# A change to a kernel

A Trainium2 kernel in raw Bass. Each change is traced through the code before it is run; then its result is given, and at the end why.

## The inputs

From the reference program:

~~~python
kernel_name = 'mk_cond_seq_d2_seqx_r4_045e4b'
~~~

The reference program's inputs, by name, type and shape:

~~~text
x: float32 [32, 256, 256]
cond_256: float32 [32, 64]
L0_cond_norm_w: float32 [256, 64]
L0_cond_up_w: float32 [2048, 256]
L0_cond_down_w: float32 [256, 1024]
L1_cond_Wd: float32 [128, 256]
L1_cond_bd: float32 [128]
L1_cond_Wu: float32 [256, 128]
L1_cond_bu: float32 [256]
L1_cond_Wdd: float32 [32768, 64]
L1_cond_bdd: float32 [32768]
L1_cond_Wdu: float32 [32768, 64]
L1_cond_bdu: float32 [32768]
~~~

## The kernel

This version passes the check below. Parts that the changes do not touch are left out, as marked.

~~~python
from contextlib import ExitStack
import concourse.bass as bass
from concourse import mybir
F32 = mybir.dt.float32
F16 = mybir.dt.float16
BF16 = mybir.dt.bfloat16
I32 = mybir.dt.int32
ALU = mybir.AluOpType
ACT = mybir.ActivationFunctionType
AX = mybir.AxisListType
P = 128
B, S, D = 32, 256, 256
C = 64
FF = 1024
BN = 128
TPB = S // P
NT = B * TPB
KD = D // P
JF = FF // P
NC = FF // 512
DELTA_SCALE = 0.1
RMS_EPS = 1e-6
QUANT_EPS = 1e-5
QMAX = 127.0
ROUND = 1.5 * 2.0 ** 23
RSQRT_GUESS = float(0x5F3759DF)
GCH = 16
BCH = 8
CHUNK = GCH * P
NGC = P // GCH
NBK = P // BCH
NGEN = 2 * NGC
GENERATED = 2 * NGEN
POOL_COLS = 1152
POOL_PIECES = 4
U_SCALE = 256.0
W_SCALE = 256.0
C_SCALE = 16.0
A_SCALE = 256.0
XT_SLOTS = 2
XN_SLOTS = 4
QT_SLOTS = 3
AM_SLOTS = 8
X1_SLOTS = 20
X1N_SLOTS = 4
X1T_SLOTS = 3
AD_SLOTS = 3
OUT_SLOTS = 3
N_SMALL = 6
N_NEWTON = 11
IDLE_FIRST = 8
IDLE_SECOND = 9
LAST_T = NT - 1
LAST_B = B - 1
LAST_ORDER = (1, 0)
HALF = FF // 2
PIECE = HALF // 2
DOWN = 3
def adapter_step(b):
    return max(2 * b + 7, NGEN + 5 + (4 * b + 2) // 3)
ADAPT = [adapter_step(b) for b in range(B)]
def adapter_splits(s):
    return [b for b in range(B) if (min(ADAPT[b] - 2, NT - 4 + b - (B - 4)) if b < LAST_B else NT - 2) == s]
def scales(s):
    return [b for b in range(1, B) if max(2 * b - 2, 1) == s]
def chunk(s, lag):
    return [s - 2 - lag] if 0 <= s - 2 - lag < NGEN else []
def sequences(s, lead):
    return [b for b in range(B) if ADAPT[b] - lead == s]
def outputs(s):
    return sequences(s, -1)
def split_tiles(s):
    return [t for t in range(NT) if max(ADAPT[t // TPB] - 4 + t % TPB, t + DOWN) == s]
def after(engine, semaphore, count):
    if count > 0:
        engine.wait_ge(semaphore, count)
def build(nc, xT, xn, condT, norm_wT, up_wT, down_wT, WdT, bd, WuT, bu, WddT, bddT, WduT, bduT, out):
    with ExitStack() as ctx:
        def sb(name, shape, dt):
            return ctx.enter_context(nc.sbuf_tensor(name, shape, dt))
        def sem(name):
            return ctx.enter_context(nc.semaphore(name))
# ... lines 83 to 116 left out
        qT = sb("qT", [P, QT_SLOTS, JF, P], BF16)
        x1 = sb("x1", [P, X1_SLOTS, D], F32)
        raw_down = x1[:, 0:JF].rearrange("p s d -> p (s d)")
        x1n = sb("x1n", [P, X1N_SLOTS, 2, D], F16)
        x1T = sb("x1T", [P, X1T_SLOTS, 2 * KD, TPB, P], F16)
        ad_hi = sb("ad_hi", [P, AD_SLOTS, 2, 256], F16)
# ... lines 123 to 133 left out
        bank = [ctx.enter_context(nc.psum_tensor(f"bank{i}", [P, 512], F32)) for i in range(8)]
# ... lines 135 to 144 left out
        qT_ps = [bank[0], bank[1], bank[2], bank[3]]
        x61_ps, x62_ps, x63_hi_ps, x63_lo_ps = bank[0], bank[1], bank[2], bank[3]
        last_mid_ps = [bank[1], bank[0]]
        last_out_ps = [bank[3], bank[2]]
# ... lines 149 to 188 left out
        qn_done = sem("qn_done")
        last_q_done = sem("last_q_done")
        last_qn_done = sem("last_qn_done")
        turn = sem("turn")
        qT_done = [sem(f"qT_done{i}") for i in range(QT_SLOTS)]
        y_full = sem("y_full")
        x1_done = sem("x1_done")
        x1_hi_done = sem("x1_hi_done")
        x1_lo_done = sem("x1_lo_done")
        x1T_done = [sem(f"x1T_done{i}") for i in range(X1N_SLOTS)]
        ad_hi_done = sem("ad_hi_done")
        ad_done = sem("ad_done")
        mid_full = sem("mid_full")
        relu_done = sem("relu_done")
        last_mid_hi_done = sem("last_mid_hi_done")
        last_mid_done = sem("last_mid_done")
        ident_ready = sem("ident_ready")
        q_turned = sem("q_turned")
        qT_a_done = sem("qT_a_done")
        qT_v_done = sem("qT_v_done")
        low60_done = sem("low60_done")
        x_turned = sem("x_turned")
        x61T_done = sem("x61T_done")
        x62T_done = sem("x62T_done")
        x63T_hi_done = sem("x63T_hi_done")
        x63T_lo_done = sem("x63T_lo_done")
        stored_last = sem("stored_last")
        mid_done = sem("mid_done")
        o_full = sem("o_full")
        outb_done = sem("outb_done")
        out_done = sem("out_done")
        stored = [sem(f"stored{i}") for i in range(OUT_SLOTS)]
        def up_part(part, c, k):
            return part[:, c, k].rearrange("p v f -> p (v f)")
        def slot_count(n, slots):
            return 16 * (n // slots + 1)
        def ad_views(b, w):
            src = adapt[:, w, b, :].rearrange("p (x h m) -> p h x m", h=2, x=NBK)
            hi, lo = (part[:, w].rearrange("p (h x m) -> p h x m", h=2, x=NBK) for part in ad_parts(b))
            return src, hi, lo
        def ad_parts(b):
            if b >= B - 2:
                return late_ad_hi[:, b - B + 2], late_ad_lo[:, b - B + 2]
            return ad_hi[:, b % AD_SLOTS], ad_lo[:, b % AD_SLOTS]
        def mids(b):
            return (late_mid, late_mid_hi, late_mid_lo) if b in (B - 3, LAST_B) else (mid[:], mid_hi[:], mid_lo[:])
        block = ctx.enter_context(nc.Block())
        @block.sync
        def _(sp):
            def load_x(b):
                after(sp, xs_done, b - XT_SLOTS + 1)
                sp.dma_start(xT_s[:, b % XT_SLOTS], xT[b]).then_inc(ld_xT[b % XT_SLOTS], 16)
                after(sp, x1_done, (b - XN_SLOTS + 1) * TPB)
                sp.dma_start(xn_s[:, b % XN_SLOTS], xn[b]).then_inc(ld_xn[b % XN_SLOTS], 16)
            def load_chunk(q):
                after(sp, w_lo_v, q - 1)
                after(sp, w_lo_p, q - 1)
                src, at = (WddT, q) if q < NGC else (WduT, q - NGC)
                sp.dma_start(stage[:, q % 2, :], src[:, at * CHUNK:(at + 1) * CHUNK]).then_inc(ld_stage[q % 2], 16)
            def transpose_q(t):
                sp.wait_ge(qn_done, t + 1)
                after(sp, y_full, t - QT_SLOTS + 1)
                sp.sem_inc(turn)
                sp.dma_start(qT[:, t % QT_SLOTS], qn[:, t % 2], transpose=True).then_inc(qT_done[t % QT_SLOTS], 16)
            def transpose_x1(t):
                if t < LAST_T - 3:
                    sp.wait_ge(x1_lo_done, t + 1)
                else:
                    sp.wait_ge(x1_hi_done, t + 1)
                    sp.wait_ge(low60_done, 1)
                after(sp, mid_full, t // TPB - X1T_SLOTS + 1)
                sp.sem_inc(turn)
                sp.dma_start(x1T[:, t // TPB % X1T_SLOTS, :, t % TPB], x1n[:, t % X1N_SLOTS].rearrange("p h d -> p (h d)"),
                             transpose=True).then_inc(x1T_done[t % X1N_SLOTS], 16)
            def store(b):
                sp.wait_ge(out_done, b + 1)
                sp.dma_start(out[b], out_s[:, b % OUT_SLOTS]).then_inc(stored[b % OUT_SLOTS], 16)
            def store_last():
                for n, i in enumerate(LAST_ORDER):
                    sp.wait_ge(out_done, LAST_B + 1 + n)
                    sp.dma_start(out[LAST_B, :, i], late_out[:, i]).then_inc(stored_last, 16)
            sp.dma_start(cond2[0:C, :], condT).then_inc(ld_cond, 16)
            load_x(0)
            for n in range(NC * KD):
                sp.dma_start(raw_up[:, n // KD, n % KD], up_wT[:, n // KD, n % KD]).then_inc(ld_up[n], 16)
            load_x(1)
            sp.dma_start(raw_down, down_wT).then_inc(ld_down, 16)
            load_chunk(0)
            load_x(2)
            for i, (w, b) in enumerate(((WdT, bddT), (WuT, bduT))):
# ... lines 279 to 282 left out
            load_chunk(1)
            for s in range(NT):
                for t in split_tiles(s - 1):
                    transpose_x1(t)
                if s >= 1:
                    transpose_q(s - 1)
                for b in sequences(s, -2):
                    store(b)
                if s % TPB == 0 and 2 < s // TPB + 2 < B:
# ... lines 292 to 298 left out
            store_last()
            sp.wait_ge(turn, 2 * NT - 4)
            for i in range(OUT_SLOTS):
                sp.wait_ge(stored[i], 16 * len(range(i, LAST_B, OUT_SLOTS)))
            sp.wait_ge(stored_last, 16 * TPB)
        @block.gpsimd
        def _(pool):
            nc.gpsimd.memset(threehalf[:], 1.5).then_inc(const_ready, 1)
            nc.gpsimd.memset(zero[:], 0.0).then_inc(const_ready, 1)
            nc.gpsimd.memset(cdiag_hi[:], 0.0).then_inc(const_ready, 1)
            nc.gpsimd.memset(cdiag_lo[:], 0.0).then_inc(const_ready, 1)
            nc.gpsimd.memset(ones[:], 1.0).then_inc(const_ready, 1)
            def low_part(q):
                pool.wait_ge(w_hi_p, q + 1)
                piece = POOL_COLS // POOL_PIECES
                for i in range(POOL_PIECES):
                    cols = slice(CHUNK - POOL_COLS + i * piece, CHUNK - POOL_COLS + (i + 1) * piece)
                    ins = nc.gpsimd.tensor_tensor(wsplit[:, q % 2, 1, cols], stage[:, q % 2, cols],
                                                  wsplit[:, q % 2, 0, cols], ALU.subtract)
                ins.then_inc(w_lo_p, 1)
            def rsqrt(b):
                nh, y, tmp = nwt[:, 1], nwt[:, 2], nwt[:, 3]
                pool.wait_ge(guess_done, b * 2 + 2)
                for n in range(3):
                    at = (b - 1) * N_NEWTON + 4 * n
                    if n:
                        pool.wait_ge(newton, at)
                    nc.gpsimd.tensor_tensor(tmp, y, y, ALU.mult).then_inc(newton, 1)
                    pool.wait_ge(newton, at + 1)
                    nc.gpsimd.tensor_tensor(tmp, tmp, nh, ALU.mult).then_inc(newton, 1)
                    pool.wait_ge(newton, at + 2)
                    nc.gpsimd.tensor_tensor(tmp, tmp, threehalf[:], ALU.add).then_inc(newton, 1)
                    pool.wait_ge(newton, at + 3)
                    if n < 2:
                        nc.gpsimd.tensor_tensor(y, y, tmp, ALU.mult).then_inc(newton, 1)
                    else:
                        after(pool, hid_done, (b - XN_SLOTS + 1) * TPB * NC)
                        nc.gpsimd.tensor_tensor(rms[:, b % XN_SLOTS], y, tmp, ALU.mult).then_inc(rms_done, 1)
            def dequantization(t):
                if t == 0:
                    pool.wait_ge(tern_ready, 1)
                pool.wait_ge(amax127_done, t + 1)
                a = amax[:, t % AM_SLOTS]
                nc.gpsimd.tensor_tensor(a[:, 3:4], a[:, 1:2], wsum[:, 1:2], ALU.mult).then_inc(deq_done, 1)
            def adapter_low(b):
                pool.wait_ge(ad_hi_done, b * 2 + 2)
                for w in range(2):
                    src, hi, lo = ad_views(b, w)
                    ins = nc.gpsimd.tensor_tensor(lo, src, hi, ALU.subtract)
                ins.then_inc(ad_done, 1)
            def identity():
                pool.wait_ge(const_ready, 5)
                for out_i in (ident, ident_b):
                    nc.gpsimd.affine_select(out_i[:], ones[:], [[-1, P]], ALU.is_equal, 0.0, base=0, channel_multiplier=1
                                            ).then_inc(ident_ready, 1)
            def residual_low_60():
                pool.wait_ge(x1_hi_done, LAST_T - 2)
                parts = x1n[:, (LAST_T - 3) % X1N_SLOTS]
                nc.gpsimd.tensor_tensor(parts[:, 1], x1[:, (LAST_T - 3) % X1_SLOTS], parts[:, 0], ALU.subtract
                                        ).then_inc(low60_done, 1)
            def output_bias_last():
                for i in LAST_ORDER:
                    pool.wait_ge(x1_done, LAST_T + i)
                    nc.gpsimd.tensor_tensor(late_out[:, i], x1[:, (LAST_T - 1 + i) % X1_SLOTS], bu_row[:], ALU.add
                                            ).then_inc(outb_done, 1)
            def output_bias(b):
                if b == 0:
                    pool.wait_ge(ld_small, 16 * N_SMALL)
                pool.wait_ge(x1_done, b * TPB + TPB)
                after(pool, stored[b % OUT_SLOTS], 16 * (b // OUT_SLOTS))
                for i in range(TPB):
                    nc.gpsimd.tensor_tensor(out_s[:, b % OUT_SLOTS, i], x1[:, (b * TPB + i) % X1_SLOTS], bu_row[:], ALU.add
                                            ).then_inc(outb_done, 1)
            def base_sum():
                pool.wait_ge(ld_small, 16 * N_SMALL)
                nc.gpsimd.tensor_scalar(bias_raw[:], bias_raw[:], DELTA_SCALE, None, ALU.mult).then_inc(base_ready, 1)
                pool.wait_ge(base_ready, 1)
                nc.gpsimd.tensor_tensor(base[:], base[:], bias_raw[:], ALU.add).then_inc(base_ready, 1)
                pool.wait_ge(base_ready, 2)
                nc.gpsimd.tensor_scalar(base[:], base[:], A_SCALE, None, ALU.mult).then_inc(base_ready, 1)
            def middle_low(b):
                pool.wait_ge(relu_done, b * 2 + 2)
                whole, hi, lo = mids(b)
                nc.gpsimd.tensor_tensor(lo, whole, hi, ALU.subtract).then_inc(mid_done, 1)
            for s in range(NT):
                if s == 0:
                    rsqrt(1)
                for b in sequences(s, -1):
                    middle_low(b)
                if s >= 2:
                    dequantization(s - 2)
                for b in sequences(s, 0):
                    output_bias(b)
                if s == 1:
                    base_sum()
                for q in chunk(s, 0):
                    low_part(q)
                for b in scales(s):
                    if b > 1:
                        rsqrt(b)
                for b in adapter_splits(s):
                    adapter_low(b)
                if s == NT - 4:
                    identity()
            dequantization(LAST_T - 1)
            residual_low_60()
            middle_low(B - 4)
            dequantization(LAST_T)
            output_bias(B - 3)
            output_bias(B - 2)
            middle_low(B - 3)
            output_bias_last()
            middle_low(B - 2)
        @block.scalar
        def _(act):
            def high_part(q):
                act.wait_ge(ld_stage[q % 2], slot_count(q, 2))
                after(act, gen_full, 2 * q - 2)
                first, rest = slice(CHUNK - POOL_COLS, CHUNK), slice(0, CHUNK - POOL_COLS)
                nc.scalar.activation(stage[:, q % 2, first], stage[:, q % 2, first], ACT.Copy, scale=W_SCALE
                                     ).then_inc(w_scaled, 1)
                nc.scalar.activation(wsplit[:, q % 2, 0, rest], stage[:, q % 2, rest], ACT.Copy, scale=W_SCALE
                                     ).then_inc(w_hi_v, 1)
                act.wait_ge(w_scaled, q + 1)
                nc.scalar.copy(wsplit[:, q % 2, 0, first], stage[:, q % 2, first]).then_inc(w_hi_p, 1)
            def scaled_high(b):
                act.wait_ge(scale_ready, 1)
                act.wait_ge(ld_xT[b % XT_SLOTS], slot_count(b, XT_SLOTS))
                after(act, u_full, (b - 1) * TPB * NC)
                for k in range(KD):
                    nc.scalar.activation(xs_hi[:, b % 2, k], xT_s[:, b % XT_SLOTS, k], ACT.Copy,
                                         scale=scaleT[:, k, b:b + 1]).then_inc(xs_hi_done, 1)
            def squares(b):
                after(act, sq_done, b * TPB)
                act.wait_ge(ld_xn[b % XN_SLOTS], slot_count(b, XN_SLOTS))
                after(act, ms_done, b - XN_SLOTS + 1)
                for i in range(TPB):
                    nc.scalar.activation(sq_junk[:, i], xn_s[:, b % XN_SLOTS, i], ACT.Square,
                                         accum_out=ssum[:, b % XN_SLOTS, i:i + 1]).then_inc(sq_done, 1)
            def gelu(t, c):
                if c == 0 and t % TPB == 0:
                    act.wait_ge(rms_done, t // TPB + 1)
                after(act, hid_done, (t - 1) * NC + c + 1)
                act.wait_ge(u_full, t * NC + c + 1)
                nc.scalar.activation(gel[:, c], u_gate[c][:], ACT.Gelu,
                                     scale=rms[:, t // TPB % XN_SLOTS, t % TPB:t % TPB + 1]).then_inc(gelu_done, 1)
            def gelu_piece(i):
                after(act, hid_done, LAST_T * NC)
                act.wait_ge(u_full, LAST_T * NC + 2 + i)
                nc.scalar.activation(gel[:, 1, i * PIECE:(i + 1) * PIECE], piece_gate[i][:, 0:PIECE], ACT.Gelu,
                                     scale=rms[:, LAST_B % XN_SLOTS, LAST_T % TPB:LAST_T % TPB + 1]).then_inc(gelu_done, 1)
            def quantize(t):
                act.wait_ge(qscale_done, t + 1)
                part = hid[:, t % 2, 0:HALF] if t == LAST_T else hid[:, t % 2]
                nc.scalar.activation(part, part, ACT.Copy, bias=ROUND,
                                     scale=amax[:, t % AM_SLOTS, 2:3]).then_inc(q_done, 1)
            def quantized(t):
                act.wait_ge(q_done, t + 1)
                if t >= 2:
                    act.wait_ge(qT_done[(t - 2) % QT_SLOTS], slot_count(t - 2, QT_SLOTS))
                cols = slice(0, HALF if t == LAST_T else FF)
                nc.scalar.activation(qn[:, t % 2, cols], hid[:, t % 2, cols], ACT.Copy, bias=-ROUND).then_inc(qn_done, 1)
            def residual_high(t):
                act.wait_ge(x1_done, t + 1)
                if t >= X1N_SLOTS:
                    act.wait_ge(x1T_done[t % X1N_SLOTS], slot_count(t - X1N_SLOTS, X1N_SLOTS))
                nc.scalar.copy(x1n[:, t % X1N_SLOTS, 0], x1[:, t % X1_SLOTS]).then_inc(x1_hi_done, 1)
            def qT_evacuate():
                act.wait_ge(y_full, LAST_T - QT_SLOTS + 1)
                for i in range(2):
                    act.wait_ge(q_turned, 2 * i + 1)
                    nc.scalar.copy(qT[:, LAST_T % QT_SLOTS, 2 * i:2 * i + 2].rearrange("p f q -> p (f q)"),
                                   qT_ps[i][:, 0:2 * P]).then_inc(qT_a_done, 1)
            def x61_evacuate():
                act.wait_ge(mid_full, B - 2 - X1T_SLOTS + 1)
                act.wait_ge(x_turned, 1)
                nc.scalar.copy(x1T[:, (B - 2) % X1T_SLOTS, :, 1], x61_ps[:].rearrange("p (c q) -> p c q", q=P)
                               ).then_inc(x61T_done, 1)
            def x63_hi_evacuate():
                act.wait_ge(mid_full, LAST_B - X1T_SLOTS + 1)
                act.wait_ge(x_turned, 2)
                nc.scalar.copy(x1T[:, LAST_B % X1T_SLOTS, 0:KD, 1],
                               x63_hi_ps[:, 0:KD * P].rearrange("p (c q) -> p c q", q=P)).then_inc(x63T_hi_done, 1)
            def relu_last():
                act.wait_ge(mid_done, B - 2)
                act.wait_ge(o_full, B - 2)
                for n, i in enumerate(LAST_ORDER):
                    cols = slice(i * P, (i + 1) * P)
                    act.wait_ge(mid_full, LAST_B + 1 + n)
                    nc.scalar.activation(late_mid[:, cols], last_mid_ps[i][:, 0:P], ACT.Relu, bias=bd_col[:, 0:1],
                                         scale=1.0 / A_SCALE).then_inc(relu_done, 1)
            def relu(b):
                if b == 0:
                    act.wait_ge(ld_small, 16 * N_SMALL)
                act.wait_ge(mid_full, b + 1)
                if b < B - 3:
                    after(act, mid_done, b)
                    after(act, o_full, b)
                if b == B - 2:
                    act.wait_ge(mid_done, b - 1)
                    act.wait_ge(o_full, b - 1)
                for dst in mids(b)[0:2]:
                    nc.scalar.activation(dst, mid_ps[:, 0:S], ACT.Relu, bias=bd_col[:, 0:1],
                                         scale=1.0 / A_SCALE).then_inc(relu_done, 1)
# ... lines 503 to 508 left out
            for n in range(NC * KD):
                act.wait_ge(ld_up[n], 16)
                nc.scalar.activation(up_part(up_hi, n // KD, n % KD), raw_up[:, n // KD, n % KD], ACT.Copy, scale=U_SCALE
                                     ).then_inc(up_hi_ready, 1)
            for s in range(NT):
                for b in sequences(s, -1):
                    relu(b)
                gelu(s, 0)
                if s == 0:
                    scaled_high(1)
                    squares(1)
                    gelu(0, 1)
                    act.wait_ge(ld_down, 16)
                    nc.scalar.activation(tern[:].rearrange("p j d -> p (j d)"), raw_down, ACT.Abs,
                                         accum_out=wsum[:, 0:1]).then_inc(absum_ready, 1)
                if s >= 1:
                    quantize(s - 1)
                if s < LAST_T:
                    for t in split_tiles(s):
                        residual_high(t)
                if s >= 1:
                    quantized(s - 1)
                if 0 < s < LAST_T:
                    gelu(s, 1)
                for q in chunk(s, 0):
                    high_part(q)
                if s % TPB == 0 and 1 < s // TPB + 1 < B:
                    scaled_high(s // TPB + 1)
                for b in scales(s + 1):
                    if b > 1:
                        squares(b)
            residual_high(LAST_T - 3)
            gelu_piece(0)
            gelu_piece(1)
            relu(B - 4)
            quantize(LAST_T)
            quantized(LAST_T)
            qT_evacuate()
            residual_high(LAST_T - 2)
            residual_high(LAST_T - 1)
            relu(B - 3)
            x61_evacuate()
            x63_hi_evacuate()
            relu(B - 2)
            relu_last()
        @block.vector
        def _(dve):
            dve.wait_ge(scale_full, 1)
            nc.vector.tensor_scalar(scaleT[:], mid_ps[:, 0:KD * B].rearrange("p (k b) -> p k b", k=KD),
                                    1.0, None, ALU.add).then_inc(scale_ready, 1)
            dve.wait_ge(ld_cond, 16 * 3)
            dve.wait_ge(const_ready, 4)
            for half in range(2):
                rows = slice(half * C, (half + 1) * C)
                nc.vector.tensor_scalar(cdiag_hi[rows, half], cond2[rows], C_SCALE, None, ALU.mult
                                        ).then_inc(cdiag_ready, 1)
            for half in range(2):
                rows = slice(half * C, (half + 1) * C)
                dve.wait_ge(cdiag_ready, half + 1)
                nc.vector.scalar_tensor_tensor(out=cdiag_lo[rows, half], in0=cond2[rows], scalar=C_SCALE,
                                               in1=cdiag_hi[rows, half], op0=ALU.mult, op1=ALU.subtract
                                               ).then_inc(cdiag_ready, 1)
            def low_part(q):
                cols = slice(0, CHUNK - POOL_COLS)
                dve.wait_ge(w_hi_v, q + 1)
                nc.vector.scalar_tensor_tensor(out=wsplit[:, q % 2, 1, cols], in0=stage[:, q % 2, cols], scalar=W_SCALE,
                                               in1=wsplit[:, q % 2, 0, cols], op0=ALU.mult, op1=ALU.subtract
                                               ).then_inc(w_lo_v, 1)
            def evacuate(q, n):
                w = q // NGC
                at = (q % NGC * 2 + n) * 2 * BCH
                if q == 0:
                    dve.wait_ge(base_ready, 3)
                dve.wait_ge(gen_full, 2 * q + n + 1)
                nc.vector.scalar_tensor_tensor(
                    out=adapt[:, w, :, at:at + 2 * BCH].rearrange("p b m -> p m b"),
                    in0=gen_ps[(2 * q + n) % 3][:].rearrange("p (m b) -> p m b", b=B),
                    scalar=DELTA_SCALE * A_SCALE / (W_SCALE * C_SCALE),
                    in1=base[:, w, at:at + 2 * BCH].unsqueeze(2).to_broadcast([P, 2 * BCH, B]),
                    op0=ALU.mult, op1=ALU.add).then_inc(gen_done, 1)
            def ternary_first():
                dve.wait_ge(absum_full, 1)
                nc.vector.tensor_scalar(wsum[:, 1:2], sum_ps, 1.0 / (D * FF), QUANT_EPS, ALU.mult, ALU.max
                                        ).then_inc(tern_ready, 1)
                dve.wait_ge(tern_ready, 1)
                nc.vector.reciprocal(wsum[:, 2:3], wsum[:, 1:2]).then_inc(tern_ready, 1)
                dve.wait_ge(tern_ready, 2)
                nc.vector.tensor_scalar(raw_down, raw_down, wsum[:, 2:3], ROUND, ALU.mult, ALU.add
                                        ).then_inc(tern_ready, 1)
            def ternary_second():
                dve.wait_ge(tern_ready, 3)
                nc.vector.tensor_scalar(raw_down, raw_down, ROUND + 1.0, ROUND - 1.0, ALU.min, ALU.max
                                        ).then_inc(tern_ready, 1)
            def ternary_third():
                dve.wait_ge(tern_ready, 4)
                nc.vector.tensor_scalar(tern[:].rearrange("p j d -> p (j d)"), raw_down, ROUND, None,
                                        ALU.subtract).then_inc(tern_ready, 1)
            def scaled_low(b):
                dve.wait_ge(xs_hi_done, b * KD + KD)
                for k in range(KD):
                    ins = nc.vector.scalar_tensor_tensor(
                        out=xs_lo[:, b % 2, k], in0=xT_s[:, b % XT_SLOTS, k], scalar=scaleT[:, k, b:b + 1],
                        in1=xs_hi[:, b % 2, k], op0=ALU.mult, op1=ALU.subtract)
                ins.then_inc(xs_done, 1)
            def rsqrt_guess(b):
                dve.wait_ge(sq_done, b * TPB + TPB)
                after(dve, rms_done, b)
                nc.vector.tensor_scalar(nwt[:, 0], ssum[:, b % XN_SLOTS], U_SCALE ** 2 / D, RMS_EPS * U_SCALE ** 2,
                                        ALU.mult, ALU.add).then_inc(ms_done, 1)
                dve.wait_ge(ms_done, b + 1)
                nc.vector.tensor_scalar(nwt[:, 2].bitcast(I32), nwt[:, 0].bitcast(I32), -0.5, RSQRT_GUESS,
                                        ALU.mult, ALU.add).then_inc(guess_done, 1)
                nc.vector.tensor_scalar(nwt[:, 1], nwt[:, 0], -0.5, None, ALU.mult).then_inc(guess_done, 1)
            def gate(t, c):
                dve.wait_ge(gelu_done, t * NC + c + 1)
                if c == 0:
                    after(dve, qn_done, t - 1)
                nc.vector.scalar_tensor_tensor(
                    out=hid[:, t % 2, c * 512:(c + 1) * 512], in0=u_val[c][:],
                    scalar=rms[:, t // TPB % XN_SLOTS, t % TPB:t % TPB + 1], in1=gel[:, c],
                    op0=ALU.mult, op1=ALU.mult).then_inc(hid_done, 1)
# ... lines 630 to 639 left out
            def gate_piece(i):
                dve.wait_ge(gelu_done, LAST_T * NC + 2 + i)
                cols = slice(HALF + i * PIECE, HALF + (i + 1) * PIECE)
                nc.vector.scalar_tensor_tensor(
                    out=hid[:, LAST_T % 2, cols], in0=piece_val[i][:, 0:PIECE],
                    scalar=rms[:, LAST_B % XN_SLOTS, LAST_T % TPB:LAST_T % TPB + 1], in1=gel[:, 1, i * PIECE:(i + 1) * PIECE],
                    op0=ALU.mult, op1=ALU.mult).then_inc(hid_done, 1)
# ... lines 647 to 655 left out
            def maximum_first():
                dve.wait_ge(hid_done, LAST_T * NC + 1)
                a = amax[:, LAST_T % AM_SLOTS]
                nc.vector.tensor_reduce(a[:, 0:1], hid[:, LAST_T % 2, 0:HALF], AX.X, ALU.max, apply_absolute_value=True
                                        ).then_inc(amax_done, 1)
                dve.wait_ge(amax_done, LAST_T + 1)
                nc.vector.tensor_scalar(a[:, 0:1], a[:, 0:1], QUANT_EPS, None, ALU.max).then_inc(amax_done, 1)
            def quantize_last():
                slot = LAST_T % 2
                a = amax[:, LAST_T % AM_SLOTS]
                dve.wait_ge(hid_done, LAST_T * NC + 3)
                nc.vector.tensor_reduce(a[:, 2:3], hid[:, slot, HALF + PIECE:], AX.X, ALU.max, apply_absolute_value=True
                                        ).then_inc(amax_done, 1)
                dve.wait_ge(amax_done, LAST_T + 5)
                nc.vector.tensor_scalar(a[:, 1:2], a[:, 2:3], a[:, 0:1], 1.0 / QMAX, ALU.max, ALU.mult
                                        ).then_inc(amax127_done, 1)
                dve.wait_ge(amax127_done, LAST_T + 1)
                nc.vector.reciprocal(a[:, 2:3], a[:, 1:2]).then_inc(qscale_done, 1)
                dve.wait_ge(qscale_done, LAST_T + 1)
                nc.vector.tensor_scalar(hid[:, slot, HALF:], hid[:, slot, HALF:], a[:, 2:3], ROUND, ALU.mult, ALU.add
                                        ).then_inc(last_q_done, 1)
                dve.wait_ge(last_q_done, 1)
                dve.wait_ge(qT_done[(LAST_T - 2) % QT_SLOTS], slot_count(LAST_T - 2, QT_SLOTS))
                nc.vector.tensor_scalar(qn[:, slot, HALF:], hid[:, slot, HALF:], ROUND, None, ALU.subtract
                                        ).then_inc(last_qn_done, 1)
            def residual_high_last():
                dve.wait_ge(x1_done, LAST_T + 1)
                dve.wait_ge(x1T_done[LAST_T % X1N_SLOTS], slot_count(LAST_T - X1N_SLOTS, X1N_SLOTS))
                nc.vector.tensor_copy(x1n[:, LAST_T % X1N_SLOTS, 0], x1[:, LAST_T % X1_SLOTS]).then_inc(x1_hi_done, 1)
            def qT_evacuate():
                dve.wait_ge(y_full, LAST_T - QT_SLOTS + 1)
                for i in range(2):
                    dve.wait_ge(q_turned, 2 * i + 2)
                    nc.vector.tensor_copy(qT[:, LAST_T % QT_SLOTS, 4 + 2 * i:6 + 2 * i].rearrange("p f q -> p (f q)"),
                                          qT_ps[2 + i][:, 0:2 * P]).then_inc(qT_v_done, 1)
            def x63_lo_evacuate():
                dve.wait_ge(mid_full, LAST_B - X1T_SLOTS + 1)
                dve.wait_ge(x_turned, 3)
                nc.vector.tensor_copy(x1T[:, LAST_B % X1T_SLOTS, KD:2 * KD, 1],
                                      x63_lo_ps[:, 0:KD * P].rearrange("p (c q) -> p c q", q=P)).then_inc(x63T_lo_done, 1)
            def x62_evacuate():
                dve.wait_ge(x_turned, 4)
                nc.vector.tensor_copy(x1T[:, LAST_B % X1T_SLOTS, :, 0], x62_ps[:].rearrange("p (c q) -> p c q", q=P)
                                      ).then_inc(x62T_done, 1)
            def split_last():
                dve.wait_ge(o_full, B - 2)
                for n, i in enumerate(LAST_ORDER):
                    cols = slice(i * P, (i + 1) * P)
                    dve.wait_ge(relu_done, LAST_B * 2 + 1 + n)
                    nc.vector.tensor_copy(late_mid_hi[:, cols], late_mid[:, cols]).then_inc(last_mid_hi_done, 1)
                    dve.wait_ge(last_mid_hi_done, n + 1)
                    nc.vector.tensor_tensor(late_mid_lo[:, cols], late_mid[:, cols], late_mid_hi[:, cols], ALU.subtract
                                            ).then_inc(last_mid_done, 1)
            def total_last():
                for n, i in enumerate(LAST_ORDER):
                    dve.wait_ge(o_full, LAST_B + 1 + n)
                    dve.wait_ge(outb_done, LAST_B * TPB + n + 1)
                    nc.vector.scalar_tensor_tensor(out=late_out[:, i], in0=last_out_ps[i][:, 0:D], scalar=1.0 / A_SCALE,
                                                   in1=late_out[:, i], op0=ALU.mult, op1=ALU.add).then_inc(out_done, 1)
            def residual(t):
                dve.wait_ge(y_full, t + 1)
                dve.wait_ge(deq_done, t + 1)
                after(dve, outb_done, t - X1_SLOTS + 1)
                after(dve, x1_lo_done, t - X1_SLOTS + 1)
                nc.vector.scalar_tensor_tensor(
                    out=x1[:, t % X1_SLOTS], in0=(late_y_ps if t == LAST_T - 1 else y_ps)[:, 0:D], scalar=amax[:, t % AM_SLOTS, 3:4],
                    in1=xn_s[:, t // TPB % XN_SLOTS, t % TPB], op0=ALU.mult, op1=ALU.add).then_inc(x1_done, 1)
            def residual_low(t):
                dve.wait_ge(x1_hi_done, NT if t >= LAST_T - 1 else t + 1)
                parts = x1n[:, t % X1N_SLOTS]
                nc.vector.tensor_tensor(parts[:, 1], x1[:, t % X1_SLOTS], parts[:, 0], ALU.subtract
                                        ).then_inc(x1_lo_done, 1)
            def adapter_high(b):
                if b < B - 2:
                    after(dve, o_full, b - AD_SLOTS + 1)
                if b == 0:
                    dve.wait_ge(gen_done, GENERATED)
                for w in range(2):
                    src, hi, _ = ad_views(b, w)
                    nc.vector.tensor_scalar(hi, src, 1.0, None, ALU.mult).then_inc(ad_hi_done, 1)
            def total(b):
                dve.wait_ge(o_full, b + 1)
                dve.wait_ge(outb_done, b * TPB + TPB)
                o = out_s[:, b % OUT_SLOTS].rearrange("p t d -> p (t d)")
                nc.vector.scalar_tensor_tensor(out=o, in0=out_ps[b % 2][:], scalar=1.0 / A_SCALE,
                                               in1=o, op0=ALU.mult, op1=ALU.add).then_inc(out_done, 1)
            def rsqrt_first():
                nh, y, tmp = nwt[:, 1], nwt[:, 2], nwt[:, 3]
                for n in range(3):
                    dve.wait_ge(guess_done, 2)
                    after(dve, first_root, 3 * n)
                    nc.vector.tensor_tensor(tmp, y, y, ALU.mult).then_inc(first_root, 1)
                    dve.wait_ge(first_root, 3 * n + 1)
                    nc.vector.tensor_tensor(tmp, tmp, nh, ALU.mult).then_inc(first_root, 1)
                    dve.wait_ge(first_root, 3 * n + 2)
                    if n < 2:
                        nc.vector.scalar_tensor_tensor(out=y, in0=tmp, scalar=1.5, in1=y, op0=ALU.add, op1=ALU.mult
                                                       ).then_inc(first_root, 1)
                    else:
                        nc.vector.scalar_tensor_tensor(out=rms[:, 0], in0=tmp, scalar=1.5, in1=y, op0=ALU.add, op1=ALU.mult
                                                       ).then_inc(rms_done, 1)
            scaled_low(0)
            rsqrt_guess(0)
            rsqrt_first()
            for n in range(NC * KD):
                c, k = n // KD, n % KD
                dve.wait_ge(up_hi_ready, n + 1)
                nc.vector.scalar_tensor_tensor(out=up_part(up_lo, c, k), in0=raw_up[:, c, k], scalar=U_SCALE,
                                               in1=up_part(up_hi, c, k), op0=ALU.mult, op1=ALU.subtract
                                               ).then_inc(up_ready, 1)
            for s in range(NT):
                gate(s, 0)
                if s == 0:
                    scaled_low(1)
                    rsqrt_guess(1)
                if s == 2:
                    ternary_second()
                    ternary_third()
                if s >= DOWN:
                    residual(s - DOWN)
                for b in sequences(s, -2):
                    total(b)
                for q in chunk(s, 2):
                    evacuate(q, 0)
                    evacuate(q, 1)
                if s % TPB == 1 and 1 < s // TPB + 1 < B:
                    scaled_low(s // TPB + 1)
                for b in scales(s):
                    if b > 1:
                        rsqrt_guess(b)
                for b in adapter_splits(s):
                    adapter_high(b)
                if s < LAST_T:
                    gate(s, 1)
                    quant_scale(s)
                    if s == 1:
                        ternary_first()
                    for t in split_tiles(s):
                        residual_low(t)
                for q in chunk(s, 0):
                    low_part(q)
            maximum_first()
            gate_piece(0)
            maximum_second()
            gate_piece(1)
            quantize_last()
            residual(LAST_T - 2)
            qT_evacuate()
            residual(LAST_T - 1)
            residual_low(LAST_T - 2)
            residual(LAST_T)
            residual_high_last()
            residual_low(LAST_T)
            residual_low(LAST_T - 1)
            x63_lo_evacuate()
            x62_evacuate()
            total(B - 4)
            total(B - 3)
            split_last()
            total(B - 2)
            total_last()
        @block.tensor
        def _(pe):
            def idle(n):
                for _ in range(n):
                    nc.tensor.matmul(out_ps[0][:, 0:P], ones[:], ones[:], start=True, stop=True)
            pe.wait_ge(const_ready, 5)
            idle(IDLE_FIRST)
            pe.wait_ge(ld_cond, 16 * 3)
            for k in range(KD):
# ... lines 826 to 848 left out
            def down(t):
                if t == 0:
                    pe.wait_ge(tern_ready, 5)
                pe.wait_ge(qT_done[t % QT_SLOTS], slot_count(t, QT_SLOTS))
                if t < LAST_T - 1:
                    after(pe, x1_done, t)
                else:
                    pe.wait_ge(out_done, B - 4)
                for f in range(JF):
                    ins = nc.tensor.matmul((late_y_ps if t == LAST_T - 1 else y_ps)[:, 0:D], qT[:, t % QT_SLOTS, f], tern[:, f],
                                           start=(f == 0), stop=(f == JF - 1))
                ins.then_inc(y_full, 1)
# ... lines 861 to 871 left out
            def q_transpose():
                pe.wait_ge(ident_ready, 2)
                pe.wait_ge(hid_done, LAST_T * NC + 3)
                pe.wait_ge(qn_done, NT)
                for n, pair in enumerate((0, 2, 1, 3)):
                    if n == 1:
                        pe.wait_ge(last_qn_done, 1)
                    for j in range(2):
                        f = 2 * pair + j
                        ins = nc.tensor.matmul(qT_ps[pair][:, j * P:(j + 1) * P], qn[:, LAST_T % 2, f * P:(f + 1) * P],
                                               ident_b[:], start=True, stop=True)
                    ins.then_inc(q_turned, 1)
            def down_last():
                pe.wait_ge(x1_done, LAST_T - 1)
                for n, (pair, arrived, count) in enumerate(((0, qT_a_done, 1), (2, qT_v_done, 1),
                                                            (1, qT_a_done, 2), (3, qT_v_done, 2))):
                    pe.wait_ge(arrived, count)
                    for f in (2 * pair, 2 * pair + 1):
                        ins = nc.tensor.matmul(y_ps[:, 0:D], qT[:, LAST_T % QT_SLOTS, f], tern[:, f],
                                               start=(f == 0), stop=(f == JF - 1))
                ins.then_inc(y_full, 1)
            def x_transpose(t, dst, parts):
                for c, part in enumerate(parts):
                    for k in range(KD):
                        at = (c * KD + k) * P
                        ins = nc.tensor.matmul(dst[:, at:at + P], x1n[:, t % X1N_SLOTS, part, k * P:(k + 1) * P], ident[:],
                                               start=True, stop=True)
                ins.then_inc(x_turned, 1)
# ... lines 900 to 912 left out
            def middle(b):
                for i in range(TPB):
                    t = b * TPB + i
                    if t == LAST_T - 2:
                        pe.wait_ge(x61T_done, 1)
                    else:
                        pe.wait_ge(x1T_done[t % X1N_SLOTS], slot_count(t, X1N_SLOTS))
                pe.wait_ge(ad_done, b + 1)
                after(pe, relu_done, b * 2)
                for k in range(KD):
                    hi, lo = ad_parts(b)
                    passes = ((hi, 0), (hi, 1), (lo, 0))
                    for n, (w, part) in enumerate(passes):
                        x1k = x1T[:, b % X1T_SLOTS, part * KD + k].rearrange("p t q -> p (t q)")
                        ins = nc.tensor.matmul(mid_ps[:, 0:S], w[:, 0, k * P:(k + 1) * P], x1k,
                                               start=(k == 0 and n == 0), stop=(k == KD - 1 and n == 2))
                ins.then_inc(mid_full, 1)
            def output(b):
                pe.wait_ge(mid_done, b + 1)
                after(pe, out_done, b - 1)
                if b == B - 3:
                    pe.wait_ge(x1_done, LAST_T)
                (_, m_hi, m_lo), (w_hi, w_lo) = mids(b), ad_parts(b)
                for i in range(TPB):
                    passes = ((m_hi, w_hi), (m_hi, w_lo), (m_lo, w_hi))
                    for n, (a, w) in enumerate(passes):
                        ins = nc.tensor.matmul(out_ps[b % 2][:, i * D:(i + 1) * D], a[:, i * P:(i + 1) * P],
                                               w[:, 1], start=(n == 0), stop=(n == 2))
                ins.then_inc(o_full, 1)
            def middle_last(i):
                hi, lo = ad_parts(LAST_B)
                if i == 1:
                    pe.wait_ge(ad_done, LAST_B + 1)
                    pe.wait_ge(x61T_done, 1)
                    pe.wait_ge(x63T_hi_done, 1)
                else:
                    pe.wait_ge(x62T_done, 1)
                for n, (w, part) in enumerate(((hi, 0), (lo, 0), (hi, 1))):
                    if i == 1 and n == 2:
                        pe.wait_ge(x63T_lo_done, 1)
                    for k in range(KD):
                        ins = nc.tensor.matmul(last_mid_ps[i][:, 0:P], w[:, 0, k * P:(k + 1) * P],
                                               x1T[:, LAST_B % X1T_SLOTS, part * KD + k, i],
                                               start=(k == 0 and n == 0), stop=(k == KD - 1 and n == 2))
                ins.then_inc(mid_full, 1)
            def output_last():
                w_hi, w_lo = ad_parts(LAST_B)
                for count, i in enumerate(LAST_ORDER):
# ... lines 961 to 965 left out
                    ins.then_inc(o_full, 1)
            for s in range(NT):
                if s % TPB == 0:
                    pe.wait_ge(xs_done, s // TPB + 1)
# ... lines 970 to 972 left out
                if s < LAST_T:
                    up(s, 1)
                else:
                    up_last(0)
                    up_last(1)
                if s == 1:
                    pe.wait_ge(absum_ready, 1)
                    nc.tensor.matmul(sum_ps, ones[:], wsum[:, 0:1], start=True, stop=True).then_inc(absum_full, 1)
                for q in chunk(s, 1):
                    generate(q)
                for b in outputs(s):
                    output(b)
                for b in sequences(s, 0):
                    middle(b)
            down(LAST_T - 2)
            middle(B - 3)
            output(B - 4)
            down(LAST_T - 1)
            q_transpose()
            down_last()
            pe.wait_ge(x1_lo_done, LAST_T - 2)
            x_transpose(LAST_T - 2, x61_ps, (0, 1))
            output(B - 3)
            pe.wait_ge(x1_hi_done, NT)
            x_transpose(LAST_T, x63_hi_ps, (0,))
            pe.wait_ge(x1_lo_done, LAST_T - 1)
            x_transpose(LAST_T, x63_lo_ps, (1,))
            pe.wait_ge(x1_lo_done, LAST_T)
            x_transpose(LAST_T - 1, x62_ps, (0, 1))
            middle(B - 2)
            middle_last(1)
            middle_last(0)
            output(B - 2)
            output_last()
def kernel(x, cond_256, L0_cond_norm_w, L0_cond_up_w, L0_cond_down_w, L1_cond_Wd, L1_cond_bd, L1_cond_Wu,
           L1_cond_bu, L1_cond_Wdd, L1_cond_bdd, L1_cond_Wdu, L1_cond_bdu):
    import numpy as np
    import concourse.bacc as bacc
    from concourse.bass_utils import run_bass_kernel_spmd
    lay = np.ascontiguousarray
    x = np.asarray(x)
    arrays = {
        "xT": lay(x.reshape(B, P, TPB, KD, P).transpose(0, 4, 3, 2, 1).reshape(B, P, KD, S)),
        "xn": lay(x.reshape(B, P, TPB, D)),
        "condT": lay(np.asarray(cond_256).T),
        "norm_wT": lay(np.asarray(L0_cond_norm_w).T),
        "up_wT": lay(np.asarray(L0_cond_up_w).reshape(2, NC, 512, KD, P).transpose(4, 1, 3, 0, 2).reshape(P, NC, KD, 1024)),
        "down_wT": lay(np.asarray(L0_cond_down_w).reshape(D, JF, P).transpose(2, 1, 0).reshape(P, JF * D)),
        "WdT": lay(np.asarray(L1_cond_Wd).reshape(NBK, BCH, KD, P).transpose(3, 0, 2, 1).reshape(P, 256)),
        "bd": lay(np.asarray(L1_cond_bd).reshape(BN, 1)),
# ... lines 1023 to 1030 left out
    args = [nc.dram_tensor(f"in_{n}", a.shape, F32, kind="ExternalInput").ap() for n, a in arrays.items()]
    args.append(nc.dram_tensor("out_0", (B, P, TPB, D), F32, kind="ExternalOutput").ap())
# ... lines 1033 to 1036 left out
~~~

## The check

Each version is built for the chip and then run in the instruction-level simulator with its race detector on. The run must end, and the outputs must be finite and agree with the reference within bounds. A version can fail by a data race, a semaphore race, a deadlock, NaN or inf, wrong values, a read of memory that it has not written, or a refusal by the build. The simulator fills memory that was never written with NaN and refuses most reads of bytes that still belong to an earlier tile. The race detector takes semaphore waits and drains, with what follows from them, as order. Queue order serves between TensorE's matmuls and transposes, except in the row-tile case below; on another engine it does not order a compute instruction's write after an earlier compute instruction's read, whatever the distance. It also counts as data races, when nothing orders them, two engines on one PSUM bank and 32-partition quadrant, reads included; two matmuls from different row tiles of one tiling mode into one bank and quadrant; and two Pool instructions in which different Q7 cores both read or both write the same 16 partitions, the cores being counted from each operand's start partition. A wait on an engine's compute instruction covers its earlier compute instructions. Most reads of SBUF or PSUM bytes last written under another tensor's name are refused, padding included.

## Change 1, to the kernel above

~~~diff
--- before.py
+++ after.py
@@ -206,7 +206,8 @@
         q_turned = sem("q_turned")
         qT_a_done = sem("qT_a_done")
         qT_v_done = sem("qT_v_done")
-        low60_done = sem("low60_done")
+        last_x1_hi_done = sem("last_x1_hi_done")
+        late_lo_done = sem("late_lo_done")
         x_turned = sem("x_turned")
         x61T_done = sem("x61T_done")
         x62T_done = sem("x62T_done")
@@ -251,11 +252,10 @@
                 sp.sem_inc(turn)
                 sp.dma_start(qT[:, t % QT_SLOTS], qn[:, t % 2], transpose=True).then_inc(qT_done[t % QT_SLOTS], 16)
             def transpose_x1(t):
-                if t < LAST_T - 3:
+                if t < LAST_T - 4:
                     sp.wait_ge(x1_lo_done, t + 1)
                 else:
-                    sp.wait_ge(x1_hi_done, t + 1)
-                    sp.wait_ge(low60_done, 1)
+                    sp.wait_ge(late_lo_done, t - LAST_T + 5)
                 after(sp, mid_full, t // TPB - X1T_SLOTS + 1)
                 sp.sem_inc(turn)
                 sp.dma_start(x1T[:, t // TPB % X1T_SLOTS, :, t % TPB], x1n[:, t % X1N_SLOTS].rearrange("p h d -> p (h d)"),
@@ -351,11 +351,11 @@
                 for out_i in (ident, ident_b):
                     nc.gpsimd.affine_select(out_i[:], ones[:], [[-1, P]], ALU.is_equal, 0.0, base=0, channel_multiplier=1
                                             ).then_inc(ident_ready, 1)
-            def residual_low_60():
-                pool.wait_ge(x1_hi_done, LAST_T - 2)
-                parts = x1n[:, (LAST_T - 3) % X1N_SLOTS]
-                nc.gpsimd.tensor_tensor(parts[:, 1], x1[:, (LAST_T - 3) % X1_SLOTS], parts[:, 0], ALU.subtract
-                                        ).then_inc(low60_done, 1)
+            def residual_low(t):
+                pool.wait_ge(x1_hi_done, t + 1)
+                parts = x1n[:, t % X1N_SLOTS]
+                nc.gpsimd.tensor_tensor(parts[:, 1], x1[:, t % X1_SLOTS], parts[:, 0], ALU.subtract
+                                        ).then_inc(late_lo_done, 1)
             def output_bias_last():
                 for i in LAST_ORDER:
                     pool.wait_ge(x1_done, LAST_T + i)
@@ -396,19 +396,22 @@
                 for b in scales(s):
                     if b > 1:
                         rsqrt(b)
+                if s == LAST_T - 1:
+                    residual_low(LAST_T - 4)
                 for b in adapter_splits(s):
                     adapter_low(b)
                 if s == NT - 4:
                     identity()
+            output_bias(B - 3)
             dequantization(LAST_T - 1)
-            residual_low_60()
+            residual_low(LAST_T - 3)
             middle_low(B - 4)
             dequantization(LAST_T)
-            output_bias(B - 3)
+            residual_low(LAST_T - 2)
+            middle_low(B - 3)
             output_bias(B - 2)
-            middle_low(B - 3)
+            middle_low(B - 2)
             output_bias_last()
-            middle_low(B - 2)
         @block.scalar
         def _(act):
             def high_part(q):
@@ -526,6 +529,8 @@
                 if s < LAST_T:
                     for t in split_tiles(s):
                         residual_high(t)
+                if s == LAST_T:
+                    gelu_piece(0)
                 if s >= 1:
                     quantized(s - 1)
                 if 0 < s < LAST_T:
@@ -537,16 +542,15 @@
                 for b in scales(s + 1):
                     if b > 1:
                         squares(b)
+            gelu_piece(1)
             residual_high(LAST_T - 3)
-            gelu_piece(0)
-            gelu_piece(1)
             relu(B - 4)
             quantize(LAST_T)
             quantized(LAST_T)
             qT_evacuate()
             residual_high(LAST_T - 2)
+            relu(B - 3)
             residual_high(LAST_T - 1)
-            relu(B - 3)
             x61_evacuate()
             x63_hi_evacuate()
             relu(B - 2)
@@ -681,7 +685,7 @@
             def residual_high_last():
                 dve.wait_ge(x1_done, LAST_T + 1)
                 dve.wait_ge(x1T_done[LAST_T % X1N_SLOTS], slot_count(LAST_T - X1N_SLOTS, X1N_SLOTS))
-                nc.vector.tensor_copy(x1n[:, LAST_T % X1N_SLOTS, 0], x1[:, LAST_T % X1_SLOTS]).then_inc(x1_hi_done, 1)
+                nc.vector.tensor_copy(x1n[:, LAST_T % X1N_SLOTS, 0], x1[:, LAST_T % X1_SLOTS]).then_inc(last_x1_hi_done, 1)
             def qT_evacuate():
                 dve.wait_ge(y_full, LAST_T - QT_SLOTS + 1)
                 for i in range(2):
@@ -721,7 +725,10 @@
                     out=x1[:, t % X1_SLOTS], in0=(late_y_ps if t == LAST_T - 1 else y_ps)[:, 0:D], scalar=amax[:, t % AM_SLOTS, 3:4],
                     in1=xn_s[:, t // TPB % XN_SLOTS, t % TPB], op0=ALU.mult, op1=ALU.add).then_inc(x1_done, 1)
             def residual_low(t):
-                dve.wait_ge(x1_hi_done, NT if t >= LAST_T - 1 else t + 1)
+                if t < LAST_T:
+                    dve.wait_ge(x1_hi_done, t + 1)
+                else:
+                    dve.wait_ge(last_x1_hi_done, 1)
                 parts = x1n[:, t % X1N_SLOTS]
                 nc.vector.tensor_tensor(parts[:, 1], x1[:, t % X1_SLOTS], parts[:, 0], ALU.subtract
                                         ).then_inc(x1_lo_done, 1)
@@ -764,6 +771,8 @@
                                                in1=up_part(up_hi, c, k), op0=ALU.mult, op1=ALU.subtract
                                                ).then_inc(up_ready, 1)
             for s in range(NT):
+                if s == LAST_T:
+                    total(B - 5)
                 gate(s, 0)
                 if s == 0:
                     scaled_low(1)
@@ -773,8 +782,9 @@
                     ternary_third()
                 if s >= DOWN:
                     residual(s - DOWN)
-                for b in sequences(s, -2):
-                    total(b)
+                if s < LAST_T:
+                    for b in sequences(s, -2):
+                        total(b)
                 for q in chunk(s, 2):
                     evacuate(q, 0)
                     evacuate(q, 1)
@@ -791,7 +801,8 @@
                     if s == 1:
                         ternary_first()
                     for t in split_tiles(s):
-                        residual_low(t)
+                        if t < LAST_T - 4:
+                            residual_low(t)
                 for q in chunk(s, 0):
                     low_part(q)
             maximum_first()
@@ -802,7 +813,6 @@
             residual(LAST_T - 2)
             qT_evacuate()
             residual(LAST_T - 1)
-            residual_low(LAST_T - 2)
             residual(LAST_T)
             residual_high_last()
             residual_low(LAST_T)
@@ -990,15 +1000,15 @@
             down(LAST_T - 1)
             q_transpose()
             down_last()
+            pe.wait_ge(late_lo_done, 3)
+            x_transpose(LAST_T - 2, x61_ps, (0, 1))
+            pe.wait_ge(last_x1_hi_done, 1)
+            x_transpose(LAST_T, x63_hi_ps, (0,))
+            pe.wait_ge(x1_lo_done, LAST_T - 3)
+            x_transpose(LAST_T, x63_lo_ps, (1,))
             pe.wait_ge(x1_lo_done, LAST_T - 2)
-            x_transpose(LAST_T - 2, x61_ps, (0, 1))
+            x_transpose(LAST_T - 1, x62_ps, (0, 1))
             output(B - 3)
-            pe.wait_ge(x1_hi_done, NT)
-            x_transpose(LAST_T, x63_hi_ps, (0,))
-            pe.wait_ge(x1_lo_done, LAST_T - 1)
-            x_transpose(LAST_T, x63_lo_ps, (1,))
-            pe.wait_ge(x1_lo_done, LAST_T)
-            x_transpose(LAST_T - 1, x62_ps, (0, 1))
             middle(B - 2)
             middle_last(1)
             middle_last(0)
~~~

### Trace

1. The diff in order.
- Semaphores: `low60_done` goes; `last_x1_hi_done` and `late_lo_done` come.
- SP `transpose_x1`: t < 59 waits `x1_lo_done`, t ≥ 59 waits `late_lo_done >= t - 58`.
- Pool: `residual_low_60` becomes `residual_low(t)` on `x1n`, `x1`, `late_lo_done`. It is called for 59 (s = 62), 60 and 61. `output_bias(29)`, `output_bias(30)`, `middle_low(29)` and `middle_low(30)` are reordered.
- ACT: `gelu_piece(0)` moves before `quantized(62)`, `gelu_piece(1)` before `residual_high(60)`, `relu(29)` before `residual_high(62)`.
- DVE: `residual_high_last` raises `last_x1_hi_done`; lows 59 and 61 are dropped; `total(27)` moves before `gate(63, 0)`.
- PE: new waits before the x transposes; `output(29)` follows all four.

2. Loop ranges. For b ≥ 22, `ADAPT[b]` = 2b+7: 61, 63, 65 for b = 27, 28, 29. For late tiles `split_tiles(s)` gives t = s-3, so s = 62 gives 59 and s = 63 gives 60. Early tiles also fall at s ≤ 62. Hence ACT makes highs 0..59 in its loop, then 60, 61, 62; DVE makes high 63. The DVE loop makes lows 0..58, as `if t < LAST_T - 4` excludes 59.

3. Does any `x1_lo_done` target exceed what is raised? The loop leaves 59, `residual_low(63)` makes 60, `residual_low(62)` makes 61. PE waits 60 for `x63_lo_ps` and 61 for `x62_ps`, in that order. SP waits at most 59, for t = 58. `residual(63)` waits 44. Every target is met by the intended increment, all from DVE.

4. Do the other two counters line up? `x1_hi_done` comes only from ACT and ends at 63. Pool waits 60, 61, 62 for tiles 59, 60, 61; DVE waits 63 for tile 62. Tile 63 uses `last_x1_hi_done` 1. `late_lo_done` comes only from Pool: 1 for 59, 2 for 60, 3 for 61. SP asks 1 and 2, PE asks 3. No two engines raise one counter, so a semaphore race has no source here.

5. Are the `x1n` slots protected? Pool's low(59) writes slot 3, part 1. Its wait `x1_hi_done >= 60` follows ACT's wait on `x1T_done[3]` for tile 55, so the earlier DMA read is over. Tile 63 reuses slot 3. `residual_high_last` waits `x1T_done[3]` for tile 59, and that DMA waited `late_lo_done >= 1`, which covers Pool's read and write. Low(62) in slot 2 follows `x1_hi_done` 63, behind ACT's wait for tile 58. Low(61) in slot 1 is likewise behind the wait for 57. The DMA of 60 needs `late_lo_done` 2, which implies the high part. The `x1` slots of 59..61 are not rewritten later. Closed by `act.wait_ge(x1T_done[...])`.

6. Is the Pool operation legal? `tensor_tensor` has `x1` in F32, `x1n` in F16 and SBUF only, starting at partition 0, as other Pool work does. Reading `parts[:, 0]` follows ACT's write through `x1_hi_done`. No PSUM operand appears.

7. Can s = 62 stall? Pool's low(59) needs `residual_high(59)` on ACT, which needs `x1_done` 60, from `residual(59)` at DVE s = 62. That needs `deq_done` 60, given by Pool at s = 61. Pool's `dequantization(60)` precedes low(59), so DVE's `residual(60)` is not held. `adapter_low(30)` and `adapter_low(31)` follow and need DVE highs of s = 62, which do not wait on Pool's low(59).

8. Can `total(27)` before `gate(63, 0)` stall? It needs `o_full` 28, from `output(27)` at PE s = 62. That needs `mid_done` 28: Pool `middle_low(27)` at the head of s = 62, after ACT `relu(27)` at s = 62. That relu needs `mid_full` 28, from PE s = 61. `outb_done` 56 comes from Pool s = 61. Printed PE work ahead of `output(27)` depends only on earlier DVE steps. Lines 970 to 972 are left out. No cycle in what is printed. The in-loop call at s = 63 is suppressed by `if s < LAST_T`, so `total(27)` runs once.

9. ACT's tail. `gelu_piece(0)` waits `hid_done` 126 and `u_full` 128. `gel[:, 1]` was last read by `gate(62, 1)`, which is `hid_done` 126. `gelu_done` runs 127, 128, 129 as `gate_piece` expects. `up_last` is left out; it is ahead of `down(61)` on PE, whereas `quantized(62)` feeds the later `down(62)`, so no printed path makes it wait on ACT's later work.
One order is lost: `residual_high(60)` used to put `x1_done` 61, hence `gate(63, 0)`, before the pieces. Could a piece read now meet DVE's read of `u_val[0]` in a shared bank? PE's write of that piece would itself have to follow that gate read, and `u_full` then carries the order to ACT. No printed line shows a shared bank.

10. `relu(29)` earlier: it needs `mid_full` 30 from `middle(29)`, which follows `down(61)`. `middle(29)` waits the DMA of 59 and `ad_done` 30, neither behind ACT's `residual_high(62)`. `late_mid` is written once before `relu_last`, which waits `mid_done` 30 and `o_full` 30. Its definition is left out.

11. Pool's tail for deadlock. `output_bias(29)` needs `x1_done` 60 and `stored[2]` 144, met by store(26), the ninth on that slot. `residual_low(60)` needs ACT after `gelu_piece(1)`. `middle_low(28)` needs `relu(28)`; `dequantization(63)` needs `quantize_last`. `residual_low(61)` needs ACT past `qT_evacuate`, which needs PE `q_transpose`. PE reaches that after `output(28)`, fed by `middle_low(28)`, earlier on Pool, and `down(62)`, needing `out_done` 28. `middle_low(29)` follows `relu(29)`. `output_bias(30)` needs `stored[0]` 160, through store(27) in SP's s = 63. `middle_low(30)` needs `relu(30)`, hence `middle(30)`. `output_bias_last` then gives `outb_done` 63 and 64, as `total_last` expects. The order stays 28, 29, 30 for `mid_done`.

12. PE's tail: `late_lo_done` 3, then `last_x1_hi_done`, then `x1_lo_done` 60, then 61. Low(62) needs `residual_high(62)`, which needs `x1_done` 63 and is behind `relu(29)` only. `output(29)` comes after, fed by `middle_low(29)`. ACT's and DVE's evacuations before the totals do not wait on `output(29)`. `x_turned` keeps its order: 61, 63 high, 63 low, 62.

13. Banks. The transposes overwrite banks 0, 2, 3, 1. `down_last` has waited `qT_a_done` 2 and `qT_v_done` 2, so those reads are over. `middle_last(1)` into bank 0 waits `x61T_done`; `middle_last(0)` into bank 1 waits `x62T_done`. `output(29)` keeps its `x1_done` 63 wait, which covers a read of `late_y_ps`. `output(30)` waits `out_done` 29. The Trainium skill's PSUM page makes ordering per bank and quadrant the requirement; these waits give it.

14. Weighing: no printed count is missed, no cycle appears, and no tile's low part is made twice or omitted. The riskiest new access is Pool's write of slot 3 for tile 59, later reused by DVE for 63. It is closed by `dve.wait_ge(x1T_done[LAST_T % X1N_SLOTS], ...)` behind SP's `late_lo_done` wait. The residual doubt is in `up_last` and the left-out definitions. The forecast is a pass.

Verdict before the run: it passes the check (chance of passing: 88 in 100).

### Result

The version passed the check. It also gave the right result on a Trainium2 chip.

## Why change 1 passed

A near version failed with a semaphore race:

~~~text
SemaphoreRace: DVE (I-5321) increments semaphore 157:x1_hi_done from 63 to 64 and is not ordered after Pool (I-2062)'s wait for it >= 62, which can be met by Activation (I-3563) (incremented it to 62) and also by this update: on hardware the wait may pass after either.
~~~

From that version to this one:

~~~diff
--- before.py
+++ after.py
@@ -207,4 +207,5 @@
         qT_a_done = sem("qT_a_done")
         qT_v_done = sem("qT_v_done")
+        last_x1_hi_done = sem("last_x1_hi_done")
         late_lo_done = sem("late_lo_done")
         x_turned = sem("x_turned")
@@ -685,5 +686,5 @@
                 dve.wait_ge(x1_done, LAST_T + 1)
                 dve.wait_ge(x1T_done[LAST_T % X1N_SLOTS], slot_count(LAST_T - X1N_SLOTS, X1N_SLOTS))
-                nc.vector.tensor_copy(x1n[:, LAST_T % X1N_SLOTS, 0], x1[:, LAST_T % X1_SLOTS]).then_inc(x1_hi_done, 1)
+                nc.vector.tensor_copy(x1n[:, LAST_T % X1N_SLOTS, 0], x1[:, LAST_T % X1_SLOTS]).then_inc(last_x1_hi_done, 1)
             def qT_evacuate():
                 dve.wait_ge(y_full, LAST_T - QT_SLOTS + 1)
@@ -725,5 +726,8 @@
                     in1=xn_s[:, t // TPB % XN_SLOTS, t % TPB], op0=ALU.mult, op1=ALU.add).then_inc(x1_done, 1)
             def residual_low(t):
-                dve.wait_ge(x1_hi_done, NT if t >= LAST_T - 1 else t + 1)
+                if t < LAST_T:
+                    dve.wait_ge(x1_hi_done, t + 1)
+                else:
+                    dve.wait_ge(last_x1_hi_done, 1)
                 parts = x1n[:, t % X1N_SLOTS]
                 nc.vector.tensor_tensor(parts[:, 1], x1[:, t % X1_SLOTS], parts[:, 0], ALU.subtract
@@ -999,5 +1003,5 @@
             pe.wait_ge(late_lo_done, 3)
             x_transpose(LAST_T - 2, x61_ps, (0, 1))
-            pe.wait_ge(x1_hi_done, NT)
+            pe.wait_ge(last_x1_hi_done, 1)
             x_transpose(LAST_T, x63_hi_ps, (0,))
             pe.wait_ge(x1_lo_done, LAST_T - 3)
~~~

The easiest place to break was Pool's `pool.wait_ge(x1_hi_done, t + 1)` for tile 61, which waits for 62. ACT raises `x1_hi_done` for tiles 0 to 62. What keeps the wait unambiguous is that DVE's `residual_high_last` now ends in `.then_inc(last_x1_hi_done, 1)`, so only ACT can meet a wait on `x1_hi_done`.

The near version still raised `x1_hi_done` there. Its message names DVE (I-5321), which raises the semaphore from 63 to 64 and is not ordered after Pool (I-2062)'s wait for 62. By the code, DVE's copy waits for `x1_done` 64 and a tile 59 transpose. Neither requires Pool's tile 61 wait, nor ACT's tile 61 copy, to be over. DVE's increment could therefore stand in for ACT's, and Pool could subtract an unwritten high part (not run on a chip).

The kernel before the change also shared the counter. There `residual_low_60` stood before `dequantization(LAST_T)` on Pool, and DVE's `residual(LAST_T)` waits `deq_done` 64, so DVE's increment followed that Pool wait. Tile 61's low part was DVE's own work. Now `residual_low(LAST_T - 2)` follows `dequantization(LAST_T)`, so that cover does not reach its wait. The deciding rule, that a wait must not be open to different unordered increments, comes from the message.

The trace in hindsight. The forecast was right. Step 4 decided it: `x1_hi_done` is raised only by ACT, ending at 63, and tile 63 has its own semaphore. Step 14 instead ranked the slot 3 reuse as the riskiest place; the near run points to the semaphore.

Step 12 is false in "is behind relu(29) only": on ACT `residual_high(62)` also stands behind `qT_evacuate` and `residual_high(61)`, and it waits `x1T_done[2]` for tile 58. No cycle follows from that.

Step 9 leaned on the left-out `up_last`, guessing that PE's piece write follows the gate read, and step 10 on the left-out definition of `late_mid`. The pass shows that the checker found neither a race nor a deadlock there.

To carry over. When a change puts a waiting instruction on a queue after the instruction whose increment another engine waits for, check whether a second engine's increment of the same semaphore can now meet that wait, and give that engine its own semaphore if so.
